# A change to a kernel

A Trainium2 kernel in raw Bass. Each change is traced through the code before it is run; then its result is given, and at the end why.

## The inputs

The reference program's inputs, by name, type and shape:

~~~text
x: float32 [12500, 16]
src: int32 [400000]
dst: int32 [400000]
edge_attr_8: float32 [400000, 8]
node_vec1: float32 [12500, 1]
L0_gnn_W1: float32 [16, 96]
L0_gnn_a_src1: float32 [3, 32]
L0_gnn_a_dst1: float32 [3, 32]
L0_gnn_b1: float32 [96]
L0_gnn_W2: float32 [96, 32]
L0_gnn_a_src2: float32 [1, 32]
L0_gnn_a_dst2: float32 [1, 32]
L0_gnn_b2: float32 [32]
L0_gnn_Wf: float32 [32, 16]
L0_gnn_bf: float32 [16]
L1_gnn_W1: float32 [16, 32]
L1_gnn_b1: float32 [32]
L1_gnn_gamma: float32 [32]
L1_gnn_beta: float32 [32]
L1_gnn_W2: float32 [32, 16]
L1_gnn_b2: float32 [16]
L2_gnn_W1: float32 [64, 32]
L2_gnn_b1: float32 [64]
L2_gnn_W2: float32 [16, 64]
L2_gnn_b2: float32 [16]
L3_gnn_W_msg_tp: float32 [16, 8, 16]
L3_gnn_W_msg_lin: float32 [16, 16]
L3_gnn_W_upd_tp: float32 [16, 16, 16]
L3_gnn_W_upd_lin: float32 [16, 16]
~~~

## The kernel

This version passes the check below. Parts that the changes do not touch are left out, as marked.

~~~python
import numpy as np
import concourse.bass as bass
from concourse import mybir
from contextlib import ExitStack
F32 = mybir.dt.float32
BF16 = mybir.dt.bfloat16
F16 = mybir.dt.float16
I32 = mybir.dt.int32
ALU = mybir.AluOpType
ACT = mybir.ActivationFunctionType
AX = mybir.AxisListType
P = 128
N, E = 12500, 400000
LANE = E // P
CH = 125
NCH = LANE // CH
# ... lines 17 to 23 stand in the diff
LS = NCH * SC
NT = 100
NP = NT * P
XT = 25
FULL, REST = N // P, N % P
D = 16
BE = 4
PC = 40
PARTS, PART_T = 2, mybir.dt.float32r
NB = PC // BE
PCH = CH - PC
MR = P // D
MJ = -(-NT // MR)
H1, C1 = 3, 32
C2 = 32
HID = 64
# ... lines 40 to 42 left out
class Chain:
    def __init__(self, eng, sem):
        self.eng, self.sem, self.n, self.base, self.starts = eng, sem, 0, [], []
# ... lines 46 to 48 left out
    def wait(self):
        self.eng.wait_ge(self.sem, sum(self.base[1:], self.base[0]) + self.n if self.base else self.n)
# ... lines 51 to 53 left out
    def enter(self, i, per):
        self.base.append(i * per)
        self.starts.append(self.n)
    def leave(self, count, per):
        assert self.n - self.starts[-1] == per, (self.n - self.starts[-1], per)
        self.n = self.starts.pop() + count * per
        self.base.pop()
def over_chunks(eng, body, chain=None, per=0):
    with eng.Fori(0, PAIRS) as j:
        if chain:
            chain.enter(j, 2 * per)
        body(2 * j, 0, j)
        body(2 * j + 1, 1, j)
        if chain:
            chain.leave(PAIRS, 2 * per)
    body(NCH - 1, 0, PAIRS)
# ... lines 70 to 73 left out
def bc(ap, shape, axis):
    return ap.unsqueeze(axis).to_broadcast(shape)
class Ctx:
    def __init__(self, nc, stack):
        self.nc, self.stack, self.count = nc, stack, 0
    def sb(self, name, shape, dt=F32):
        return self.stack.enter_context(self.nc.sbuf_tensor(name, shape, dt))[tuple(slice(None) for _ in shape)]
    def ps(self, name, shape, dt=F32):
        return self.stack.enter_context(self.nc.psum_tensor(name, shape, dt))[tuple(slice(None) for _ in shape)]
    def sem(self, name):
        sem = self.stack.enter_context(self.nc.semaphore(name))
        self.stack.callback(self.nc.sync.sem_clear, sem)
        return sem
    def pool_dma_sem(self, name):
        sem = self.stack.enter_context(self.nc.semaphore(name))
        self.stack.callback(self.nc.gpsimd.sem_clear, sem)
        self.stack.callback(self.nc.gpsimd.dma_reset, range(sem.num, sem.num + 1))
        return sem
    def dram(self, name, shape, dt=F32):
        return self.nc.dram_tensor(name, shape, dt).ap()
# ... lines 94 to 103 left out
        staged, transposed, copied, product, evacuated = (
            c.sem(name + s) for s in ("_staged", "_transposed", "_copied", "_product", "_evacuated"))
# ... lines 106 to 135 left out
                def transpose(n, b):
                    pe.wait_ge(staged, n + 1)
                    pe.nop(nofuse=True)
                    for g in range(GRP):
                        mm = pe.transpose(pT[b][:, g * P:(g + 1) * P], stage[b][:, g, :], k.ident[:, :])
                    mm.then_inc(transposed, 1)
# ... lines 142 to 191 left out
        shape = [P, NT, x.shape[2]]
# ... lines 193 to 207 left out
def store_nodes(k, name, parts, table):
    with ExitStack() as st:
        c = Ctx(k.nc, st)
        stored = c.sem(name + "_stored")
        with k.nc.Block() as block:
            @block.sync
            def _(s):
                at = 0
                view = table[0:NP, :].rearrange("(t p) f -> p t f", p=P)
                for part in parts:
                    w = part.shape[2]
                    s.dma_start(view[:, :, at:at + w], part).then_inc(stored, 16)
                    at += w
                s.wait_ge(stored, 16 * len(parts))
def vector_block(k, name, body):
    with ExitStack() as st:
        step = Ctx(k.nc, st).sem(name + "_step")
        with k.nc.Block() as block:
            @block.vector
            def _(v):
                body(v, Chain(v, step))
# ... lines 229 to 231 left out
        T = c.sb(name + "_T", [F, P])
# ... lines 233 to 235 left out
        out_sem, in_sem, step, shifted, back = (
            c.sem(name + s) for s in ("_out", "_in", "_step", "_shifted", "_back"))
        got, sent = c.pool_dma_sem(name + "_got"), c.pool_dma_sem(name + "_sent")
        buf, table = k.lanes[0:P, 0:F], k.carried[0:P + 1, 0:F]
# ... lines 240 to 276 left out
    tab = k.dram(name + "_tab", [NP, 3])
# ... lines 278 to 280 left out
        row = c.sb(name + "_row", [P, 3])
# ... lines 282 to 315 left out
        shape = [P, XT, F]
# ... lines 317 to 374 left out
def gather_column_loop(g, k, i, j, b, table, G, stage, staged, freed, credit, got, index, count=CH):
# ... lines 376 to 378 left out
    g.nop(nofuse=True)
# ... lines 380 to 391 left out
        loaded, made, step, whole_out = (t.sem(s) for s in ("su_loaded", "su_made", "su_step", "su_whole"))
# ... lines 393 to 512 left out
def scan_chunk(v, ch, data, keep, carry, F, op=ALU.mult, op1=ALU.add, at=0):
# ... lines 514 to 520 left out
    oh_lo = [c.sb(f"{name}_oh_lo{o}", [P, GRP, P], BF16) for o in range(2)]
    oh_hi = [c.sb(f"{name}_oh_hi{o}", [P, GRP, NT], BF16) for o in range(2)]
    acc = [c.ps(f"{name}_acc{o}", [P, 512]) for o in range(3)]
    cleared, ready, used, counted, zero_made, zeroed = (
        c.sem(name + s) for s in ("_cleared", "_ready", "_used", "_counted", "_zero_made", "_zeroed"))
# ... lines 526 to 532 left out
    def vector_first(v):
        v.memset(zeros[:, :], 0.0).then_inc(zero_made, 1)
        for o in range(2):
            v.memset(oh_lo[o][:, :, :], 0.0).then_inc(cleared, 1)
        v.wait_ge(cleared, 2)
    def vector(v, ch, i, q):
        at = bass.ds(i * CH + q * GRP, GRP)
        v.wait_ge(used, i * NG + q + 1)
        for o, (lo, hi) in enumerate(digits_of):
            v.tensor_tensor(oh_lo[o][:, :, :], bc(lo[:, at], [P, GRP, P], 2),
                            bc(k.iota[:, :], [P, GRP, P], 1), ALU.is_equal).then_inc(ready, 1)
            v.tensor_tensor(oh_hi[o][:, :, :], bc(hi[:, at], [P, GRP, NT], 2),
                            bc(k.iota[:, 0:NT], [P, GRP, NT], 1), ALU.is_equal).then_inc(ready, 1)
# ... lines 546 to 555 left out
    def tensor(pe, i, q, direct):
        pe.wait_ge(ready, (i * NG + q) * 4 + 4)
        for o in range(2):
            for g in range(GRP):
                mm = pe.matmul(acc[2 if o and direct else o][:, 0:NT], oh_lo[o][:, g, :], oh_hi[o][:, g, :], start=False, stop=True,
                               skip_group_check=True)
        mm.then_inc(used, 1)
# ... lines 563 to 565 left out
    def __init__(self, vector, tensor, steps, ranges, vector_first=None, vector_last=None, tensor_first=None,
                 scalar=None, tensor_rows=None):
        none = lambda eng: None
        self.vector, self.tensor, self.steps, self.ranges = vector, tensor, steps, ranges
        self.groups = sum(end - start for start, end, _ in ranges)
        self.vector_first, self.vector_last = vector_first or none, vector_last or none
        self.tensor_first, self.scalar, self.tensor_rows = tensor_first or none, scalar or none, tensor_rows
    def vector_groups(self, v, ch, i):
        v.nop(nofuse=True)
# ... lines 575 to 581 left out
        for start, end, direct in self.ranges:
# ... lines 583 to 589 left out
        S = [c.sb(f"{name}_S{b}", [P, CH, heads]) for b in range(2)]
# ... lines 591 to 639 left out
def gat_weigh(k, name, F, heads, edges, scans, first, carry):
    FX = F - heads
    FO = heads * FX + heads
# ... lines 643 to 797 left out
    def vector(v, ch, i, q):
        at = bass.ds(i * CH + q * GRP, GRP)
        ch(v.tensor_copy(src_f[:, :], k.src_i[:, at]))
        n = i * SG + (q - DG)
        v.wait_ge(rowed, n + 1)
        for g in range(GRP):
            ins = v.scalar_tensor_tensor(out=junk[g][:, :], in0=pB[:, 0:(g + 1) * P],
                                         scalar=src_f[:, g:g + 1], in1=k.earlier[:, (GRP - 1 - g) * P:],
                                         op0=ALU.is_equal, op1=ALU.mult, accum_out=k.cnt5[:, g:g + 1])
            ch.loose(ins)
        ch.wait()
        v.tensor_copy(k.rank[:, at], k.cnt5[:, :]).then_inc(used, 1)
        v.wait_ge(used, n + 2)
    def tensor(pe, i, q, direct):
        pe.wait_ge(used, i * SG + (q - DG) + 1)
        for g in range(GRP):
            at = bass.ds(i * CH + q * GRP + g, 1)
            pe.matmul(pB[:, g * P:(g + 1) * P], k.src_lo[:, at].to_broadcast([P, P]), k.ident_b[:, :],
                      start=True, stop=False)
            mm = pe.matmul(pB[:, g * P:(g + 1) * P], k.src_hi[:, at].to_broadcast([P, P]), k.ident128_b[:, :],
                           start=False, stop=True)
        mm.then_inc(rowed, 1)
# ... lines 820 to 824 left out
    table = k.free_place
    oh_lo = c.sb(name + "_oh_lo", [P, GRP, P], BF16)
    oh_hi = c.sb(name + "_oh_hi", [P, GRP, NT], BF16)
# ... lines 828 to 830 left out
    rowed, hot, hotT, looked, added, copied, ranked = (
        c.sem(name + s) for s in ("_rowed", "_hot", "_hotT", "_looked", "_added", "_copied", "_ranked"))
    def vector(v, ch, i, q):
        n = i * groups + (q - q0)
        at = bass.ds(i * CH + q * GRP, GRP)
# ... lines 836 to 858 left out
    def tensor(pe, i, q, direct):
        n = i * groups + (q - q0)
        pe.wait_ge(hotT, n + 1)
        pe.wait_ge(copied, n + 1)
        for g in range(GRP):
            mm = pe.matmul(pR[:, g * NT:(g + 1) * NT], loT[:, g, :], table[:, :], start=True, stop=True)
        mm.then_inc(looked, 1)
        for g in range(GRP):
            mm = pe.matmul(pT[:, 0:NT], oh_lo[:, g, :], oh_hi[:, g, :], start=False, stop=True,
                           skip_group_check=True)
        mm.then_inc(added, 1)
# ... lines 870 to 875 left out
def scatter_column_loop(g, k, i, j, b, view, M, stage, staged, ready, sent, parts=1):
# ... lines 877 to 889 left out
        turned = c.ps(name + "_turned", [PC, NCH * P])
        node = c.sb(name + "_node", [PC, NCH * P], I32)
        part = c.sb(name + "_part", [PC, NCH * P], I32)
        both = c.sb(name + "_both", [PC, 2, NCH * P], F16)
# ... lines 894 to 920 left out
class Match:
    def __init__(self, k, c, name, left):
        self.k = k
        self.part = [c.sb(f"{name}_part{n}", [P, MJ * MR, D], PART_T) for n in range(PARTS)]
        self.left = left
        self.row = c.sb(name + "_row", [P, 2, PC * P], F16)
        self.hot = [c.sb(f"{name}_hot{b}", [P, MJ, BE * P], PART_T) for b in range(2)]
        self.kept = [c.sb(f"{name}_kept{b}", [P, BE * P]) for b in range(2)]
        self.first = c.sb(name + "_first", [P, MJ])
        self.slot = c.sb(name + "_slot", [P, 1])
        self.slots = c.sb(name + "_slots", [P, MR])
        self.fold = c.sb(name + "_fold", [P, D])
        self.acc = [c.ps(f"{name}_acc{b}", [P, 512]) for b in range(2)]
# ... lines 934 to 945 left out
        for part in self.part:
            ch(v.tensor_scalar(part[:, NT:, :].rearrange("p r f -> p (r f)"), k.iota[:, 0:(MJ * MR - NT) * D], 0.0, None, ALU.mult))
        ch(v.tensor_copy(self.left[:, :, :], values))
        for part in self.part[0:PARTS - 1]:
# ... lines 950 to 959 left out
        at = slice(m * BE * P, (m + 1) * BE * P)
# ... lines 961 to 972 left out
    def multiply(self, pe, i, m):
        n = i * NB + m
        pe.wait_ge(self.heated, n * MJ + MJ)
        pe.wait_ge(self.masked, n + 1)
        for j in range(MJ):
            for part in range(PARTS):
                mm = pe.matmul(self.acc[m % 2][:, :],
# ... lines 980 to 982 left out
        mm.then_inc(self.multiplied, 1)
    def mask(self, v, i, m):
# ... lines 985 to 987 left out
        v.scalar_tensor_tensor(out=self.kept[m % 2][:, :], in0=self.row[:, 1, m * BE * P:(m + 1) * BE * P],
                               scalar=self.slot[:, 0:1], in1=self.acc[m % 2][:, :],
                               op0=ALU.is_equal, op1=ALU.mult).then_inc(self.masked, 1)
    def collapse(self, pe, i, m):
# ... lines 992 to 994 left out
        at = (m % 2) * 256
        for e in range(BE):
            mm = pe.matmul(self.out[:, at + e * D:at + (e + 1) * D], self.kept[m % 2][:, e * P:(e + 1) * P],
                           self.fold[:, :], start=True, stop=True)
        mm.then_inc(self.folded, 1)
    def empty(self, v, G, i, m):
        n = i * NB + m
        v.wait_ge(self.folded, n + 3)
        at = (m % 2) * 256
        v.tensor_copy(G[:, PCH + m * BE:PCH + (m + 1) * BE, :],
# ... lines 1005 to 1056 stand in the diff
        G = [c.sb(f"{name}_G{b}", [P, CH, F]) for b in range(2)]
        X = [c.sb(f"{name}_X{b}", [P, CH, F]) for b in range(2)]
        M = [c.sb(f"{name}_M{b}", [P, CH, F]) for b in range(2)]
# ... lines 1060 to 1063 left out
        T = c.sb(name + "_T", [P, CH, 2, D])
# ... lines 1065 to 1070 left out
        hid = c.sb(name + "_hid", [P, 2, GRP * P // 2])
# ... lines 1072 to 1078 stand in the diff
        free = [c.sem(f"{name}_free{b}") for b in range(2)]
# ... lines 1080 to 1086 left out
        HALF = GRP * P // 2
        with k.nc.Block() as block:
# ... lines 1089 to 1107 left out
            def _(v):
                for b in range(2):
# ... lines 1110 to 1116 stand in the diff
                def reflect(out, y, n):
                    tmp = T[:, :, 1, :]
# ... lines 1119 to 1122 left out
                def chunk(i, b, j, direct_before):
# ... lines 1124 to 1133 left out
                    def evacuate(q):
                        v.wait_ge(vectored, i * NG + q + 1)
                        v.tensor_tensor(V[:, bass.ds(q * GRP, GRP), :, :].rearrange("p c n d -> p c (n d)"),
                                        pV[:, 0:GRP * 2 * D].rearrange("p (c n) -> p c n", c=GRP),
                                        bc(b2[:, :], [P, GRP, 2 * D], 1), ALU.add).then_inc(evacuated, 1)
                    def group_dots(q):
                        at = bass.ds(q * GRP, GRP)
                        ch.loose(v.tensor_tensor(sq[:, :, 0:2, :], V[:, at, :, :], V[:, at, :, :], ALU.mult))
# ... lines 1142 to 1173 stand in the diff
                    v.wait_ge(evacuated, (i + 1) * NG)
                    group_dots(NG - 1)
                    lengths = dots[:, :, 0:2]
                    ch(v.tensor_scalar(lengths, lengths, 1e-24, None, ALU.max))
# ... lines 1178 to 1191 stand in the diff
                    v.tensor_tensor(O[:, :, :], A, bc(G[b][:, :, D], [P, CH, D], 2),
# ... lines 1193 to 1196 left out
                                                      ALU.mult, ALU.add))
# ... lines 1198 to 1204 stand in the diff
                    chunk(2 * j + 1, 1, j, True)
                    chunk(2 * j + 2, 0, j + 1, True)
# ... lines 1207 to 1214 stand in the diff
                def chunk(i, direct_before):
                    def transpose(n):
                        pe.wait_ge(paired, n + 1)
                        pe.nop(nofuse=True)
                        for g in range(GRP):
                            mm = pe.transpose(pT[:, g * P:(g + 1) * P],
                                              pair[:, g, :, :].rearrange("p n d -> p (n d)"), k.ident[:, :])
                        mm.then_inc(transposed, 1)
                    def hidden_layer(n):
                        pe.wait_ge(copied, n + 1)
                        for h in range(2):
                            mm = pe.matmul(pH[:, h, 0:HALF], w1[:, :], pairT[:, h, :], start=True, stop=True)
                        mm.then_inc(hidden, 1)
                    def vectors(n):
                        pe.wait_ge(relued, n + 1)
                        flat = hid[:, :, :].rearrange("p a q -> p (a q)")
                        for g in range(GRP):
# ... lines 1232 to 1250 stand in the diff
                    vectors(i * NG + (NG - 1))
                sums.tensor_first(pe)
                chunk(0, False)
                with pe.Fori(0, PAIRS) as j:
                    chunk(2 * j + 1, True)
                    chunk(2 * j + 2, True)
# ... lines 1257 to 1262 stand in the diff
                    a.wait_ge(transposed, n + 1)
                    a.activation(pairT[:, :, :].rearrange("p a q -> p (a q)"), pT[:, 0:GRP * P],
                                 ACT.Copy).then_inc(copied, 1)
                def relu(n):
                    a.wait_ge(hidden, n + 1)
                    a.activation(hid[:, :, :], pH[:, :, 0:HALF], ACT.Relu, bias=b1[:, 0:1]).then_inc(relued, 1)
# ... lines 1269 to 1276 left out
            def _(s):
# ... lines 1278 to 1280 left out
                def chunk(i, b, j, more):
                    s.wait_ge(scanned, i + 1)
                    s.dma_start(rows(scans)[:, cols(i), :], O[:, :, :]).then_inc(stored, 16)
# ... lines 1284 to 1293 left out
                s.wait_ge(stored, 16 * (NCH + 1))
def src_order_scan(k, name, messages, scans, carry, F, find_keep):
    with ExitStack() as st:
# ... lines 1297 to 1302 left out
        cleared, scanned, step, prevd, whole = (
            c.sem(name + s) for s in ("_cleared", "_scanned", "_step", "_prevd", "_whole"))
        extra = 3 if find_keep else 0
        with k.nc.Block() as block:
            @block.sync
            def _(s):
# ... lines 1309 to 1329 left out
                if find_keep:
                    s.wait_ge(whole, 1)
                    s.dma_start(k.by_src["whole_row"].rearrange("a p -> p a"), k.whole[:, :]).then_inc(whole, 16)
# ... lines 1333 to 1336 left out
            def _(v):
                ch = Chain(v, step)
                ch(v.memset(carry[:, 0:D], 0.0))
                if find_keep:
                    v.memset(prev[:, :], -1.0).then_inc(cleared, 1)
# ... lines 1342 to 1356 left out
                    v.wait_ge(scanned, i + 1)
# ... lines 1358 to 1364 stand in the diff
        A = [c.sb(f"{name}_A{b}", [P, CH, DE]) for b in range(2)]
        M = [c.sb(f"{name}_M{b}", [P, CH, D]) for b in range(2)]
        rstage = [c.sb(f"{name}_rstage{b}", [P, SC], I32) for b in range(2)]
        begin = c.sb(name + "_begin", [P, CH])
        outer = c.sb(name + "_outer", [P, GRP, D, DE])
# ... lines 1370 to 1376 stand in the diff
        loaded = [c.sem(f"{name}_loaded{b}") for b in range(2)]
        dfree, used, step, outered, transposed, copied, product, silued = (
# ... lines 1379 to 1381 left out
        with k.nc.Block() as block:
# ... lines 1383 to 1396 left out
            def _(v):
                ch = Chain(v, step)
                ch(v.memset(begin[:, :], 0.0))
                def chunk(i, b, j):
# ... lines 1401 to 1405 left out
                    def outer_products(q):
                        at = bass.ds(q * GRP, GRP)
                        v.wait_ge(transposed, i * NG + q + 1)
                        v.tensor_tensor(outer[:, :, :, :], bc(X[b][:, at, :], [P, GRP, D, DE], 3),
                                        bc(A[b][:, at, :], [P, GRP, D, DE], 2), ALU.mult).then_inc(outered, 1)
                    v.nop(nofuse=True)
                    with v.Fori(0, DG + 1) as q:
# ... lines 1413 to 1430 stand in the diff
                pe.sem_inc(transposed, 1)
                def transpose(n):
                    pe.wait_ge(outered, n + 1)
                    for g in range(GRP):
                        mm = pe.transpose(pT[:, g * P:(g + 1) * P],
                                          outer[:, g, :, :].rearrange("p i j -> p (i j)"), k.ident[:, :])
                    mm.then_inc(transposed, 1)
                def multiply(n):
                    pe.wait_ge(copied, n + 1)
                    for g in range(GRP):
                        mm = pe.matmul(pM[:, g * D:(g + 1) * D], outT[:, g * P:(g + 1) * P], w[:, :],
                                       start=True, stop=True)
                    mm.then_inc(product, 1)
                def chunk(i, b, j):
# ... lines 1445 to 1458 stand in the diff
                    a.wait_ge(mfree[b], j + 1)
                    a.wait_ge(dfree, i + 1)
                    a.nop(nofuse=True)
                    with a.Fori(0, NG) as q:
# ... lines 1463 to 1465 left out
                        a.wait_ge(product, n + 1)
                        a.activation(M[b][:, bass.ds(q * GRP, GRP), :],
                                     pM[:, 0:GRP * D].rearrange("p (g d) -> p g d", g=GRP), ACT.Silu,
                                     scale=norm).then_inc(silued, 1)
                over_chunks(a, chunk)
            @block.sync
            def _(s):
                def load(i, b):
                    s.dma_start(X[b][:, :, :], rows(table_view(k, D, E))[:, cols(i), :]).then_inc(loaded[b], 16)
                    s.dma_start(A[b][:, :, :], rows(attr)[:, cols(i), :]).then_inc(loaded[b], 16)
# ... lines 1476 to 1484 left out
def program(nc, x, src, dst, attr, w, out):
    with ExitStack() as st:
        k = Ctx(nc, st)
        k.src_i = k.sb("src_i", [P, LANE], I32)
        k.keep_d = k.sb("keep_d", [P, LANE])
# ... lines 1490 to 1506 stand in the diff
        k.by_src = new_order(k, "by_src")
        k.lanes = k.dram("lanes", [P, 51])
        k.spread_buf = k.dram("spread_buf", [SPREAD_SIZE])
        scan16 = k.dram("scan16", [E + P, D])
# ... lines 1511 to 1514 left out
        messages = k.dram("messages", [P * LS, D + 1])
        messages2 = k.dram("messages2", [P * LS, D])
        k.rank = k.sb("rank", [P, LANE], I32)
        k.src_lo, k.src_hi = (k.sb(n, [P, LANE], BF16) for n in ("src_lo", "src_hi"))
# ... lines 1519 to 1524 stand in the diff
                digits(k, "ds", k.src_i, k.src_lo, k.src_hi)
            match_rows(k, "mr")
            with ExitStack() as s2:
                k.h2 = Ctx(nc, s2).sb("h2", [P, NT, C2 + 2])
                gat1(k, w, dst, carry, first, y)
# ... lines 1530 to 1537 stand in the diff
# ... lines 1538 to 1554 left out
def gat1(k, w, dst, carry, first, y):
    nc = k.nc
    F = D + H1
    edges = k.dram("edges1", [P, LANE * F])
    maxes, scans = k.dram("maxes1", [E + P, H1]), k.dram("scans1", [E + P, H1 * D + H1])
    tab, stab = k.dram("tab1", [NP, F]), k.dram("stab1", [NP, 2 * H1])
    h2 = k.h2
    with ExitStack() as st:
        c = Ctx(nc, st)
        w1 = c.sb("g1_w1", [D, H1 * C1])
# ... lines 1565 to 1567 left out
        b1 = c.sb("g1_b1", [P, H1 * C1])
        w2 = c.sb("g1_w2", [H1 * C1, C2 + 2])
# ... lines 1570 to 1607 left out
        FO = H1 * D + H1
# ... lines 1609 to 1660 left out
def gat2(k, w, carry, first, y):
    nc = k.nc
    F = C2 + 1
    edges = k.dram("edges2", [P, LANE * F])
    maxes, scans = k.dram("maxes2", [E + P, 1]), k.dram("scans2", [E + P, F])
    tab, stab = k.dram("tab2", [NP, F]), k.dram("stab2", [NP, 2])
    with ExitStack() as st:
        c = Ctx(nc, st)
        b2 = c.sb("g2_b2", [P, C2])
# ... lines 1670 to 1695 left out
def root_inverse(k, name, src, out, floor):
    with ExitStack() as st:
        c = Ctx(k.nc, st)
        t = c.sb(name + "_t", [P, NT])
        ready, rooted, done = c.sem(name + "_ready"), c.sem(name + "_rooted"), c.sem(name + "_done")
        with k.nc.Block() as block:
            @block.vector
            def _(v):
                v.tensor_scalar(t[:, :], src, floor, None, ALU.max).then_inc(ready, 1)
                v.wait_ge(rooted, 1)
                v.reciprocal(out, t[:, :]).then_inc(done, 1)
            @block.scalar
            def _(a):
                a.wait_ge(ready, 1)
                a.activation(t[:, :], t[:, :], ACT.Sqrt).then_inc(rooted, 1)
def gcn(k, w, carry, y, scan16, tab16, tab16b):
    nc = k.nc
    HG = 32
# ... lines 1714 to 1716 left out
        w1, w2 = c.sb("c_w1", [D, HG]), c.sb("c_w2", [HG, D])
        b1, gamma, beta = (c.sb(n, [P, HG]) for n in ("c_b1", "c_gamma", "c_beta"))
        b2 = c.sb("c_b2", [P, D])
        dinv = c.sb("c_dinv", [P, NT])
        xs = c.sb("c_xs", [P, NT, D])
        agg = c.sb("c_agg", [P, NT, D])
# ... lines 1723 to 1739 left out
        half = SG // 2 + 1
# ... lines 1741 to 1754 left out
def batch_norm_relu(k, name, h, b1, gamma, beta, HG):
    with ExitStack() as st:
        c = Ctx(k.nc, st)
        t = c.sb(name + "_t", [P, NT, HG])
        part = c.sb(name + "_part", [P, HG])
# ... lines 1760 to 1763 left out
        shape = [P, NT, HG]
        with k.nc.Block() as block:
# ... lines 1766 to 1776 left out
            def _(v):
# ... lines 1778 to 1794 left out
# ... lines 1795 to 1801 stand in the diff
        c = Ctx(nc, st)
        w1 = c.sb("s_w1", [2 * D, 2, HID])
# ... lines 1804 to 1812 stand in the diff
            (w1[0:2 * D, 0, :], W1.rearrange("h i -> i h")),
            (w1[0:D, 1, :], W1[:, D:2 * D].rearrange("h i -> i h")),
            (w1[D:2 * D, 1, :], W1[:, 0:D].rearrange("h i -> i h")),
            (b1[0:HID, :], w["L2_gnn_b1"].rearrange("(h a) -> h a", a=1)),
            (b1[HID:2 * HID, :], w["L2_gnn_b1"].rearrange("(h a) -> h a", a=1)),
            (w2[0:HID, 0, :], W2.rearrange("o h -> h o")),
# ... lines 1819 to 1834 stand in the diff
        first_src_f = c.sb("s_first_src_f", [P, 1])
        load_small(k, "sf", [(first_src_f[:, :], rows(messages, LS)[:, 0, D:D + 1])])
# ... lines 1837 to 1839 left out
        lane_carries(k, "sq", carry[:, 0:D], D, k.by_src, ALU.add, scan16)
        extract(k, "sw", scan16, k.by_src, y, D, ALU.add)
# ... lines 1842 to 1854 stand in the diff
    norm_upd = 1.0 / float(np.float32(np.sqrt(D * D)))
    with ExitStack() as st:
        c = Ctx(nc, st)
        wm = c.sb("p_wm", [P, D])
# ... lines 1859 to 1865 stand in the diff
            (wu[:, 0, :], w["L3_gnn_W_upd_tp"][0:D // 2].rearrange("i j h -> (i j) h")),
            (wu[:, 1, :], w["L3_gnn_W_upd_tp"][D // 2:D].rearrange("i j h -> (i j) h")),
# ... lines 1868 to 1874 stand in the diff
        vector_block(k, "pj", lambda v, ch: ch(v.tensor_tensor(y[:, :, :], y[:, :, :], direct[:, :, :], ALU.add)))
        node_linear(k, "pn", y, wl[:, :], agg, D, D)
# ... lines 1877 to 1879 left out
        for half in range(2):
# ... lines 1881 to 1889 left out
        with ExitStack() as s3:
            c3 = Ctx(nc, s3)
            summed, silued = c3.sem("pa_summed"), c3.sem("pa_silued")
            with nc.Block() as block:
# ... lines 1894 to 1897 left out
                def _(a):
                    a.wait_ge(summed, 1)
                    a.activation(u[:, :, :], u[:, :, :], ACT.Silu, scale=norm_upd).then_inc(silued, 1)
# ... lines 1901 to 1927 left out
~~~

## The check

Each version is built for the chip and then run in the instruction-level simulator with its race detector on. The run must end, and the outputs must be finite and agree with the reference within bounds. A version can fail by a data race, a semaphore race, a deadlock, NaN or inf, wrong values, a read of memory that it has not written, or a refusal by the build. The simulator fills memory that was never written with NaN and refuses most reads of bytes that still belong to an earlier tile.

## Change 1, to the kernel above

~~~diff
--- before.py
+++ after.py
@@ -17,7 +17,7 @@
 PAIRS = NCH // 2
 GRP = 5
 NG = CH // GRP
-DG = 4
+DG = 12
 DC = DG * GRP
 SG = NG - DG
 SC = SG * GRP
@@ -1005,52 +1005,92 @@
                       self.out[:, at:at + BE * D].rearrange("p (e f) -> p e f", f=D)).then_inc(self.emptied, 1)
 class DirectSums:
     BANKS = 4
-    def __init__(self, c, name, wide):
-        self.wide = wide
-        self.oh_lo = [c.sb(f"{name}_ohl{b}", [P, P]) for b in range(2)]
-        self.oh_hi = [c.sb(f"{name}_ohh{b}", [P, NT]) for b in range(2)]
+    def __init__(self, k, c, name, total):
+        self.k, self.total = k, total
+        self.hot = [c.sb(f"{name}_hot{b}", [P, MJ * P], PART_T) for b in range(2)]
+        self.spot = [c.sb(f"{name}_spot{b}", [P, PARTS, MR, D], PART_T) for b in range(2)]
+        self.part = c.sb(name + "_part", [P, DC, PARTS, D], PART_T)
+        self.slot_hot = c.sb(name + "_slot_hot", [P, DC, MR])
+        self.row = c.sb(name + "_row", [P, DC])
+        self.slot = c.sb(name + "_slot", [P, DC])
+        self.slot_i = c.sb(name + "_slot_i", [P, DC], I32)
+        self.count = c.sb(name + "_count", [P, MJ * P], F16)
         self.acc = c.ps(name + "_acc", [P, self.BANKS, 512])
-        self.made, self.added, self.hot, self.out_sem = (
-            c.sem(name + s) for s in ("_made", "_added", "_hot", "_outs"))
-        self.w = NT // self.BANKS
-    def vector_first(self, v):
+        self.cleared, self.made, self.added, self.moved, self.turned, self.out_sem = (
+            c.sem(name + s) for s in ("_cleared", "_made", "_added", "_moved", "_turned", "_outs"))
+        self.w = MJ * P // self.BANKS
+    def vector_first(self, v, ch):
+        k = self.k
+        for j in range(MJ):
+            ch(v.tensor_scalar(self.count[:, j * P:(j + 1) * P], k.iota[:, :], float(j * P), None, ALU.add))
         for b in range(2):
-            v.memset(self.wide[b][:, :, :], 0.0).then_inc(self.hot, 1)
-            v.memset(self.oh_lo[b][:, :], 0.0).then_inc(self.hot, 1)
-        v.wait_ge(self.hot, 4)
+            v.tensor_scalar(self.hot[b][:, :], self.count[:, :], 0.0, None, ALU.mult).then_inc(self.cleared, 1)
+            v.tensor_scalar(self.spot[b][:, :, :, :].rearrange("p n r f -> p (n r f)"),
+                            self.count[:, 0:PARTS * P], 0.0, None, ALU.mult).then_inc(self.cleared, 1)
+        v.wait_ge(self.cleared, 4)
     def tensor_first(self, pe):
-        pe.wait_ge(self.hot, 4)
+        pe.wait_ge(self.cleared, 4)
         for b in range(2):
             self.products(pe, b, b == 0)
     def products(self, pe, b, start):
-        for q in range(self.BANKS):
-            mm = pe.matmul(self.acc[:, q, 0:self.w * D], self.oh_lo[b][:, :],
-                           self.wide[b][:, q * self.w:(q + 1) * self.w, :].rearrange("p t d -> p (t d)"),
-                           start=start, stop=True, skip_group_check=True)
+        for n in range(PARTS):
+            for q in range(self.BANKS):
+                mm = pe.matmul(self.acc[:, q, 0:self.w], self.spot[b][:, n, :, :].rearrange("p r f -> p (r f)"),
+                               self.hot[b][:, q * self.w:(q + 1) * self.w],
+                               start=start and n == 0, stop=True, skip_group_check=True)
         mm.then_inc(self.added, 1)
-    def vector(self, v, k, M, i, d, b):
+    PREPARED = 8
+    def prepare(self, v, ch, M, i):
+        k = self.k
+        at = bass.ds(i * CH, DC)
+        values = M[:, 0:DC, 0:D]
+        ch(v.tensor_copy(self.part[:, :, 0, :], values))
+        ch(v.tensor_tensor(self.part[:, :, 1, :], values, self.part[:, :, 0, :], ALU.subtract))
+        ch(v.tensor_scalar(self.slot_i[:, :], k.src_i[:, at], 7, MR - 1, ALU.logical_shift_right, ALU.bitwise_and))
+        ch(v.tensor_copy(self.slot[:, :], self.slot_i[:, :]))
+        ch(v.tensor_tensor(self.slot_hot[:, :, :], bc(self.slot[:, :], [P, DC, MR], 2),
+                           bc(k.iota[:, 0:MR], [P, DC, MR], 1), ALU.is_equal))
+        ch(v.tensor_tensor(self.row[:, :], k.src_hi[:, at], self.slot[:, :], ALU.subtract))
+        ch(v.tensor_scalar(self.row[:, :], self.row[:, :], float(P // MR), None, ALU.mult))
+        ch(v.tensor_tensor(self.row[:, :], self.row[:, :], k.src_lo[:, at], ALU.add))
+    def vector(self, v, i, d, b):
         m = i * DC + d
-        at = bass.ds(i * CH + d, 1)
+        at = bass.ds(d, 1)
         v.wait_ge(self.added, m + 1)
-        v.tensor_tensor(self.oh_lo[b][:, :], k.iota[:, :], k.src_lo[:, at].to_broadcast([P, P]),
+        v.tensor_scalar(self.hot[b][:, :], self.count[:, :], self.row[:, at], None,
                         ALU.is_equal).then_inc(self.made, 1)
-        v.tensor_tensor(self.oh_hi[b][:, :], k.iota[:, 0:NT], k.src_hi[:, at].to_broadcast([P, NT]),
-                        ALU.is_equal).then_inc(self.hot, 1)
-        v.wait_ge(self.hot, m + 5)
-        v.tensor_tensor(self.wide[b][:, :, :], bc(self.oh_hi[b][:, :], [P, NT, D], 2),
-                        M[:, bass.ds(d, 1), 0:D].to_broadcast([P, NT, D]), ALU.mult).then_inc(self.made, 1)
+        shape = [P, PARTS, MR, D]
+        v.tensor_tensor(self.spot[b][:, :, :, :],
+                        self.slot_hot[:, at, :].unsqueeze(3).to_broadcast(shape),
+                        self.part[:, at, :, :].rearrange("p a n f -> p (a n) f").unsqueeze(2).to_broadcast(shape),
+                        ALU.mult).then_inc(self.made, 1)
     def tensor(self, pe, i, d, b):
         pe.wait_ge(self.made, (i * DC + d) * 2 + 2)
         self.products(pe, b, False)
     def vector_last(self, v, out):
         v.wait_ge(self.added, NCH * DC + 2)
         for q in range(self.BANKS):
-            v.tensor_copy(out[:, q * self.w:(q + 1) * self.w, :],
-                          self.acc[:, q, 0:self.w * D].rearrange("p (t d) -> p t d", d=D)).then_inc(self.out_sem, 1)
+            v.tensor_copy(self.total[:, q * self.w:(q + 1) * self.w],
+                          self.acc[:, q, 0:self.w]).then_inc(self.moved, 1)
+        for j in range(MJ):
+            n = min(MR, NT - j * MR)
+            v.wait_ge(self.turned, j + 1)
+            v.tensor_copy(out[:, j * MR:j * MR + n, :].rearrange("p r f -> p (r f)"),
+                          self.acc[:, j // 4, (j % 4) * P:(j % 4) * P + n * D]).then_inc(self.out_sem, 1)
+    def tensor_last(self, pe):
+        pe.wait_ge(self.moved, self.BANKS)
+        for j in range(MJ):
+            pe.transpose(self.acc[:, j // 4, (j % 4) * P:(j % 4 + 1) * P], self.total[:, j * P:(j + 1) * P],
+                         self.k.ident[:, :]).then_inc(self.turned, 1)
 def release_messages(g, b, j, sent, mfree):
     g.wait_ge(sent[b], (j + 1) * (16 * SC))
     g.nop(nofuse=True).then_inc(mfree[b], 1)
-def sheaf_edges(k, name, table, scans, messages, first, carry, w1, b1, w2, b2, direct, wide):
+ROUNDS, STEPS, PER_STEP = 5, 4, (3, 3, 3, 3)
+def direct_columns(m, n):
+    start = sum(PER_STEP[0:n])
+    return [(m * sum(PER_STEP) + d, d % 2) for d in range(start, start + PER_STEP[n])]
+assert ROUNDS * sum(PER_STEP) == DC and sum(PER_STEP) % 2 == 0 and ROUNDS * STEPS < NG - 1
+def sheaf_edges(k, name, table, scans, messages, first, carry, w1, b1, w2, b2, direct):
     F = D + 1
     with ExitStack() as st:
         c = Ctx(k.nc, st)
@@ -1072,7 +1112,7 @@
         both = c.ps(name + "_pTV", [P, 1024])
         pT, pV = both[0:2 * D, 0:GRP * P], both[:, GRP * P:GRP * P + GRP * 2 * D]
         pH = c.ps(name + "_pH", [P, 2, 512])
-        sums = DirectSums(c, name + "d", wide)
+        sums = DirectSums(k, c, name + "d", T[:, :, :, :].rearrange("p c n d -> p (c n d)")[:, 0:MJ * P])
         staged = [c.sem(f"{name}_staged{b}") for b in range(2)]
         rstaged = [c.sem(f"{name}_rstaged{b}") for b in range(2)]
         got = [c.pool_dma_sem(f"{name}_got{b}") for b in range(2)]
@@ -1110,7 +1150,7 @@
                     v.sem_inc(free[b], 1)
                 ch = Chain(v, step)
                 ch(v.memset(carry[:, 0:D], 0.0))
-                sums.vector_first(v)
+                sums.vector_first(v, ch)
                 def take_off(out, y, n, part):
                     ch(v.tensor_tensor(T[:, :, 1, :], V[:, :, n, :], bc(part, [P, CH, D], 2), ALU.mult))
                     ch(v.tensor_tensor(out, y, T[:, :, 1, :], ALU.subtract))
@@ -1142,32 +1182,25 @@
                         ch.loose(v.tensor_tensor(sq[:, :, 2, :], V[:, at, 0, :], G[b][:, at, 0:D], ALU.mult))
                         ch(v.tensor_tensor(sq[:, :, 3, :], V[:, at, 1, :], X[b][:, at, 0:D], ALU.mult))
                         ch(v.tensor_reduce(dots[:, at, :], sq[:, :, :, :], axis=AX.X, op=ALU.add))
-                    def spread_column(d, half):
-                        if direct_before:
-                            sums.vector(v, k, M[1 - b], i - 1, d, half)
-                    def group_step(q, half=None):
+                    def group_step(q, direct=()):
                         v.wait_ge(transposed, i * NG + q + 1)
                         pair_group(q + 1)
                         v.wait_ge(evacuated, i * NG + q)
                         group_dots(q - 1)
-                        if half is not None:
-                            spread_column(q, half)
+                        for d, half in direct:
+                            sums.vector(v, i - 1, d, half)
                         evacuate(q)
                     pair_group(0)
                     v.wait_ge(transposed, i * NG + 1)
                     pair_group(1)
-                    spread_column(0, 0)
                     evacuate(0)
-                    with v.Fori(0, DC // 2 - 1) as m:
-                        ch.enter(m, 10)
-                        group_step(2 * m + 1, 1)
-                        group_step(2 * m + 2, 0)
-                        ch.leave(DC // 2 - 1, 10)
-                    group_step(DC - 1, 1)
-                    with v.Fori(DC, NG - 1) as q:
-                        ch.enter(q - DC, 5)
+                    with v.Fori(0, ROUNDS) as m:
+                        ch.enter(m, 5 * STEPS)
+                        for n in range(STEPS):
+                            group_step(STEPS * m + (n + 1), direct_columns(m, n) if direct_before else ())
+                        ch.leave(ROUNDS, 5 * STEPS)
+                    for q in range(ROUNDS * STEPS + 1, NG - 1):
                         group_step(q)
-                        ch.leave(NG - 1 - DC, 5)
                     v.wait_ge(evacuated, i * NG + (NG - 1))
                     group_dots(NG - 2)
                     evacuate(NG - 1)
@@ -1178,14 +1211,15 @@
                     ch(v.reciprocal(lengths, lengths))
                     ch(v.tensor_scalar(lengths, lengths, 2.0, None, ALU.mult))
                     ch(v.tensor_tensor(dots[:, :, 2:4], dots[:, :, 2:4], lengths, ALU.mult))
-                    if direct_before:
-                        v.wait_ge(sums.made, i * (2 * DC))
                     A = T[:, :, 0, :]
                     v.wait_ge(mfree[b], j + 1)
                     take_off(A, X[b][:, :, 0:D], 1, dots[:, :, 3])
                     reflect(A, A, 0)
                     ch(v.tensor_tensor(M[b][:, :, 0:D], A, bc(X[b][:, :, D], [P, CH, D], 2), ALU.mult))
                     v.tensor_copy(M[b][:, :, D], k.src_i[:, cols(i)]).then_inc(messaged, 1)
+                    if direct_before:
+                        v.wait_ge(sums.made, i * (2 * DC))
+                    sums.prepare(v, ch, M[b], i)
                     v.wait_ge(stored, (i + 1) * 16)
                     take_off(A, G[b][:, :, 0:D], 0, dots[:, :, 2])
                     reflect(A, A, 1)
@@ -1198,7 +1232,7 @@
                     ch.wait()
                     v.tensor_copy(carry[:, 0:D], O[:, CH - 1, :]).then_inc(scanned, 1)
                     v.wait_ge(scanned, i + 1)
-                per = 2 + F + 1 + 5 * NG + 4 + 2 * (2 + 5) + 1 + D
+                per = 2 + F + 1 + 5 * NG + 4 + 2 * (2 + 5) + 1 + D + sums.PREPARED
                 chunk(0, 0, 0, False)
                 with v.Fori(0, PAIRS) as j:
                     ch.enter(j, 2 * per)
@@ -1207,8 +1241,8 @@
                     ch.leave(PAIRS, 2 * per)
                 v.nop(nofuse=True)
                 with v.Fori(0, DC // 2) as m:
-                    sums.vector(v, k, M[0], NCH - 1, 2 * m, 0)
-                    sums.vector(v, k, M[0], NCH - 1, 2 * m + 1, 1)
+                    sums.vector(v, NCH - 1, 2 * m, 0)
+                    sums.vector(v, NCH - 1, 2 * m + 1, 1)
                 sums.vector_last(v, direct)
             @block.tensor
             def _(pe):
@@ -1232,19 +1266,19 @@
                             mm = pe.matmul(pV[:, g * 2 * D:(g + 1) * 2 * D], flat[:, g * P:(g + 1) * P], w2[:, :],
                                            start=True, stop=True)
                         mm.then_inc(vectored, 1)
-                    def group_step(q, d=None, half=0):
+                    def group_step(q, direct=()):
                         hidden_layer(i * NG + q)
                         transpose(i * NG + q + 1)
-                        if d is not None:
+                        for d, half in direct:
                             sums.tensor(pe, i - 1, d, half)
                         pe.wait_ge(copied, i * NG + q + 2)
                         vectors(i * NG + q)
                     transpose(i * NG)
                     group_step(0)
-                    with pe.Fori(0, DC // 2) as m:
-                        for half in range(2):
-                            group_step(2 * m + (1 + half), 2 * m + half if direct_before else None, half)
-                    with pe.Fori(DC + 1, NG - 1) as q:
+                    with pe.Fori(0, ROUNDS) as m:
+                        for n in range(STEPS):
+                            group_step(STEPS * m + (n + 1), direct_columns(m, n) if direct_before else ())
+                    for q in range(ROUNDS * STEPS + 1, NG - 1):
                         group_step(q)
                     hidden_layer(i * NG + (NG - 1))
                     pe.wait_ge(evacuated, i * NG + (NG - 1))
@@ -1257,6 +1291,7 @@
                 with pe.Fori(0, DC // 2) as m:
                     sums.tensor(pe, NCH - 1, 2 * m, 0)
                     sums.tensor(pe, NCH - 1, 2 * m + 1, 1)
+                sums.tensor_last(pe)
             @block.scalar
             def _(a):
                 def copy(n):
@@ -1358,7 +1393,7 @@
                 over_chunks(v, chunk, ch, D + extra)
                 if find_keep:
                     v.tensor_reduce(k.whole[:, :], k.keep_s[:, :], axis=AX.X, op=ALU.min).then_inc(whole, 1)
-def product_edges(k, name, attr, messages, first, w, direct, wide):
+def product_edges(k, name, attr, messages, first, w, direct):
     with ExitStack() as st:
         c = Ctx(k.nc, st)
         X = [c.sb(f"{name}_X{b}", [P, CH, D]) for b in range(2)]
@@ -1370,7 +1405,7 @@
         outT = c.sb(name + "_outT", [P, GRP * P])
         pT = c.ps(name + "_pT", [P, 1024])
         pM = c.ps(name + "_pM", [P, 512])
-        sums = DirectSums(c, name + "d", wide)
+        sums = DirectSums(k, c, name + "d", c.sb(name + "_total", [P, MJ * P]))
         rstaged = [c.sem(f"{name}_rstaged{b}") for b in range(2)]
         sent = [c.pool_dma_sem(f"{name}_sent{b}") for b in range(2)]
         mfree = [c.sem(f"{name}_mfree{b}") for b in range(2)]
@@ -1413,18 +1448,21 @@
                         outer_products(q)
                     v.wait_ge(silued, i * NG + DG)
                     v.nop(nofuse=True)
-                    with v.Fori(0, DC // 2) as m:
-                        outer_products(2 * m + (DG + 1))
-                        sums.vector(v, k, M[b], i, 2 * m, 0)
-                        outer_products(2 * m + (DG + 2))
-                        sums.vector(v, k, M[b], i, 2 * m + 1, 1)
+                    v.wait_ge(sums.made, i * (2 * DC))
+                    sums.prepare(v, ch, M[b], i)
+                    v.nop(nofuse=True)
+                    with v.Fori(0, DG // 2) as m:
+                        for half in range(2):
+                            outer_products(2 * m + (DG + 1 + half))
+                            for d in range(half * GRP, (half + 1) * GRP):
+                                sums.vector(v, i, 2 * GRP * m + d, d % 2)
                     v.wait_ge(sums.made, (i + 1) * (2 * DC))
                     v.wait_ge(outered, (i + 1) * NG)
                     v.sem_inc(dfree, 1)
                     v.sem_inc(used, 1)
                 v.sem_inc(dfree, 2)
-                sums.vector_first(v)
-                over_chunks(v, chunk, ch, 2 + D + 1)
+                sums.vector_first(v, ch)
+                over_chunks(v, chunk, ch, 2 + D + 1 + sums.PREPARED)
                 sums.vector_last(v, direct)
             @block.tensor
             def _(pe):
@@ -1445,14 +1483,16 @@
                     with pe.Fori(0, DG + 1) as q:
                         transpose(i * NG + q)
                         multiply(i * NG + q)
-                    with pe.Fori(0, DC // 2) as m:
+                    with pe.Fori(0, DG // 2) as m:
                         for half in range(2):
                             n = i * NG + 2 * m + (DG + 1 + half)
                             transpose(n)
-                            sums.tensor(pe, i, 2 * m + half, half)
+                            for d in range(half * GRP, (half + 1) * GRP):
+                                sums.tensor(pe, i, 2 * GRP * m + d, d % 2)
                             multiply(n)
                 sums.tensor_first(pe)
                 over_chunks(pe, chunk)
+                sums.tensor_last(pe)
             @block.scalar
             def _(a):
                 def chunk(i, b, j):
@@ -1490,17 +1530,10 @@
         k.ident = k.sb("ident", [P, P])
         k.iota = k.sb("iota", [P, P])
         k.part = k.sb("part", [P, 1])
-        k.before = k.sb("before", [P, P])
-        k.ones = k.sb("ones", [P, P])
-        k.ident_b = k.sb("ident_b", [P, P], BF16)
-        k.ident128_b = k.sb("ident128_b", [P, P], BF16)
-        k.earlier = k.sb("earlier", [P, GRP * P])
-        k.node_mask = k.sb("node_mask", [P, NT])
         k.whole = k.sb("whole", [P, 1])
         k.first_dst = k.sb("first_dst", [P, 1], I32)
         k.cnt5 = k.sb("cnt5", [P, GRP])
         k.x = k.sb("x", [P, NT, D])
-        y = k.sb("y", [P, NT, D])
         carry = k.sb("carry", [P, 51])
         first = k.sb("first", [P, SPREAD_F])
         k.by_dst = new_order(k, "by_dst")
@@ -1519,6 +1552,11 @@
         k.src_direct = k.sb("src_direct", [P, NT])
         with ExitStack() as s12:
             c = Ctx(nc, s12)
+            k.before, k.ones = (c.sb(n, [P, P]) for n in ("before", "ones"))
+            k.ident_b, k.ident128_b = (c.sb(n, [P, P], BF16) for n in ("ident_b", "ident128_b"))
+            k.earlier = c.sb("earlier", [P, GRP * P])
+            k.node_mask = c.sb("node_mask", [P, NT])
+            y = c.sb("y", [P, NT, D])
             with ExitStack() as s0:
                 k.dst_i = Ctx(nc, s0).sb("dst_i", [P, LANE], I32)
                 setup(k, x, src, dst)
@@ -1530,8 +1568,8 @@
                 gat2(k, w, carry, first, y)
             gcn(k, w, carry, y, scan16, tab16, tab16b)
         k.keep_s = k.sb("keep_s", [P, LS])
-        sheaf(k, w, carry, first, y, scan16, messages)
-        product(k, w, carry, first, y, scan16, messages2, attr)
+        sheaf(k, w, carry, first, scan16, messages)
+        product(k, w, carry, first, scan16, messages2, attr)
         stored = k.sem("out_stored")
         with nc.Block() as block:
             @block.sync
@@ -1795,7 +1833,7 @@
                 ch(v.tensor_tensor(h[:, :, :], h[:, :, :], bc(var[:, :], shape, 1), ALU.mult))
                 ch(v.tensor_tensor(h[:, :, :], h[:, :, :], bc(beta[:, :], shape, 1), ALU.add))
                 ch(v.tensor_scalar(h[:, :, :], h[:, :, :], 0.0, None, ALU.max))
-def sheaf(k, w, carry, first, y, scan16, messages):
+def sheaf(k, w, carry, first, scan16, messages):
     nc = k.nc
     tab = k.dram("tab5", [NP, D + 1])
     with ExitStack() as st:
@@ -1804,9 +1842,8 @@
         b1 = c.sb("s_b1", [2 * HID, 1])
         w2 = c.sb("s_w2", [2 * HID, 2, D])
         b2 = c.sb("s_b2", [P, 2 * D])
-        xd = c.sb("s_xd", [P, NT, D + 1])
+        scale = c.sb("s_scale", [P, NT])
         direct = c.sb("s_direct", [P, NT, D])
-        agg = c.sb("s_agg", [P, NT, D])
         vector_block(k, "sz", lambda v, ch: ch(v.memset(w2[:, :, :], 0.0)))
         W1, W2 = w["L2_gnn_W1"], w["L2_gnn_W2"]
         load_small(k, "sl", [
@@ -1819,16 +1856,22 @@
             (w2[HID:2 * HID, 1, :], W2.rearrange("o h -> h o")),
             (b2[:, 0:D], row_bc(w["L2_gnn_b2"])), (b2[:, D:2 * D], row_bc(w["L2_gnn_b2"]))])
         def degrees(v, ch):
-            ch(v.tensor_copy(xd[:, :, 0:D], k.x[:, :, :]))
-            ch(v.tensor_tensor(xd[:, :, D], k.by_dst["count"][:, :], k.by_src["count"][:, :], ALU.add))
-            ch(v.tensor_tensor(xd[:, :, D], xd[:, :, D], k.src_direct[:, :], ALU.add))
+            ch(v.tensor_tensor(scale[:, :], k.by_dst["count"][:, :], k.by_src["count"][:, :], ALU.add))
+            ch(v.tensor_tensor(scale[:, :], scale[:, :], k.src_direct[:, :], ALU.add))
         vector_block(k, "sd", degrees)
-        root_inverse(k, "sr", xd[:, :, D], xd[:, :, D], 1e-5)
-        store_nodes(k, "st", [xd[:, :, :]], tab)
-        spread(k, "sp", xd, D + 1, tab, first[:, 0:D + 1])
+        root_inverse(k, "sr", scale[:, :], scale[:, :], 1e-5)
+        with ExitStack() as s2:
+            xd = Ctx(nc, s2).sb("s_xd", [P, NT, D + 1])
+            def with_scale(v, ch):
+                ch(v.tensor_copy(xd[:, :, 0:D], k.x[:, :, :]))
+                ch(v.tensor_copy(xd[:, :, D], scale[:, :]))
+            vector_block(k, "sj", with_scale)
+            store_nodes(k, "st", [xd[:, :, :]], tab)
+            spread(k, "sp", xd, D + 1, tab, first[:, 0:D + 1])
         sheaf_edges(k, "se", tab, scan16, messages, first, carry,
                     w1[:, :, :].rearrange("p a h -> p (a h)"), b1, w2[:, :, :].rearrange("p a h -> p (a h)"), b2,
-                    direct, (y, agg))
+                    direct)
+        y, agg = (c.sb(n, [P, NT, D]) for n in ("s_y", "s_agg"))
         lane_carries(k, "sc", carry[:, 0:D], D, k.by_dst, ALU.add, scan16)
         extract(k, "sx", scan16, k.by_dst, agg, D, ALU.add)
         first_src = c.sb("s_first_src", [P, 1], I32)
@@ -1842,13 +1885,13 @@
         def residual(v, ch):
             ch(v.tensor_tensor(y[:, :, :], y[:, :, :], agg[:, :, :], ALU.add))
             ch(v.tensor_tensor(y[:, :, :], y[:, :, :], direct[:, :, :], ALU.add))
-            ch(v.tensor_tensor(y[:, :, :], y[:, :, :], bc(xd[:, :, D], [P, NT, D], 2), ALU.mult))
+            ch(v.tensor_tensor(y[:, :, :], y[:, :, :], bc(scale[:, :], [P, NT, D], 2), ALU.mult))
             ch(v.tensor_tensor(y[:, :, :], y[:, :, :], k.x[:, :, :], ALU.add))
             ch(v.tensor_scalar(y[:, :, :], y[:, :, :], 0.0, None, ALU.max))
             ch(v.tensor_tensor(y[:, :, :], y[:, :, :], k.x[:, :, :], ALU.add))
         vector_block(k, "sv", residual)
         layer_norm(k, "sy", y, k.x)
-def product(k, w, carry, first, y, scan16, messages, attr):
+def product(k, w, carry, first, scan16, messages, attr):
     nc = k.nc
     tab = k.dram("tab6", [NP, D])
     norm_lin = 1.0 / float(np.float32(np.sqrt(D)))
@@ -1859,7 +1902,7 @@
         wl = c.sb("p_wl", [D, D])
         wu = c.sb("p_wu", [P, 2, D])
         wo = c.sb("p_wo", [D, D])
-        agg = c.sb("p_agg", [P, NT, D])
+        y, agg = (c.sb(n, [P, NT, D]) for n in ("p_y", "p_agg"))
         direct = c.sb("p_direct", [P, NT, D])
         load_small(k, "pl", [
             (wm[:, :], w["L3_gnn_W_msg_tp"].rearrange("i j h -> (i j) h")), (wl[:, :], w["L3_gnn_W_msg_lin"]),
@@ -1868,7 +1911,7 @@
             (wo[:, :], w["L3_gnn_W_upd_lin"])])
         store_nodes(k, "pt", [k.x[:, :, :]], tab)
         spread(k, "pp", k.x, D, tab, first[:, 0:D])
-        product_edges(k, "pe", attr, messages, first, wm, direct, (y, agg))
+        product_edges(k, "pe", attr, messages, first, wm, direct)
         src_order_scan(k, "ps", messages, scan16, carry, D, False)
         lane_carries(k, "pc", carry[:, 0:D], D, k.by_src, ALU.add, scan16)
         extract(k, "px", scan16, k.by_src, y, D, ALU.add)
~~~

### Trace

1. Hunks in order.
 - DG 4→12: DC=60, SG=13, SC=65, LS=1625.
 - `DirectSums` is rewritten: float32r `hot`, `spot`, `part`; helpers `row`, `slot`, `slot_hot`, `count`; PSUM `acc` of 4 banks; semaphores `cleared`, `made`, `added`, `moved`, `turned`; new `prepare` and `tensor_last`.
 - `direct_columns` gives 5 rounds of 4 steps of 3 columns.
 - `sheaf_edges`: `total` aliases T; the DVE and PE loops are regrouped; the `made` wait moves down before `prepare`; `per` gains 8.
 - `product_edges`: own `total`, five columns per group, `prepare` after the `silued` wait.
 - `program`, `sheaf`, `product`: constants and y move to narrower scopes; `scale` replaces column D of xd.

2. Constants. MR=128//16=8, MJ=ceil(100/8)=13, MJ*P=1664, w=416. A slice of 416 fp32 is 1664 bytes, below 2 KiB. ROUNDS*12=60=DC, and 20<24, so the assert holds.

3. Does the new index map reach the right node? For t=src>>7, slot=t&7 and row=(t-slot)*16+lo=(t//8)*128+lo. `count` runs 0..1663, exact in F16 (below 2048). The matmul puts slot*16+f on partitions and row on columns. Transposing block j gives [lo, slot*16+f], copied to `out[:, j*8...]`. For j=12, n=min(8,4)=4, so 64 columns. The map is right.

4. Precision: `part[...,0]` is the rounded value and `part[...,1]` the remainder, both multiplied by one-hot data. Both matmul operands are float32r, as in Match. In `spot`, [P,1,8,1] and [P,2,1,16] broadcast to [P,2,8,16], three free dimensions, the rank that `outer_products` also uses.

5. Are the first accumulations sound? `cleared` gets 2 increments per b, four in all. `products(0, True)` uses start only for n=0 on each bank, then n=1 adds; later matmuls have start False. The PSUM page of the Trainium skill says the first clears the bank's bits and later ones add. Inputs were zeroed. Closed.

6. Is each double buffer free? Initial products bring `added` to 2. Column m waits for m+1: m=0 needs 1, m=1 needs 2, m=2 needs 3, which is column 0 done. Last column m=1499 needs 1500. PE waits for made 2m+2. 60 is even, so parity carries across chunks; product's 10m+d has parity d%2.

7. Is single-buffered `part` overwritten early? Sheaf chunk i waits for made >= i*120 before `prepare`: every vector product of chunk i-1 is complete. For i=1 that is 120, for i=24 it is 2880. Product waits similarly at its start, and `silued` >= i*NG+12 covers 60 columns. M is now read only inside `prepare`, whose operations are chained, so moving the wait past M's rewrite is harmless.

8. Chain counts: `prepare` has eight `ch` calls, matching PREPARED. Steps 1..20 give 100 and 21..23 give 15; the same 23 steps existed before (the old loops covered q=1..23). `enter(m, 20)` matches four steps of 5.

9. Can DVE and PE block each other in sheaf? At step q, DVE makes pair q+1, dots, three columns, then waits for `vectored`. PE does hidden q, transpose q+1, three columns, then vectors q. Column d+2 on DVE needs PE's column d, which precedes vectors(q). Both run q=1..20 with columns and 21..23 without. In product, both do outer/transpose n, then five columns. No cycle.

10. Storage. Sheaf PSUM: 2+2+4=8 banks. T has 125*2*16=4000 floats, enough for 1664, and its last DVE uses are behind chain waits. The printed SBUF growth is partly offset by scoped names; the total cannot be formed. `scale` is written by `degrees` and `root_inverse` before `with_scale`. Printed uses of `k.earlier` and `k.ident_b` lie in the ranking code; the uses of `k.before` and `k.ones` are left out.

11. The tail. DVE copies four banks to `total`, incrementing `moved` to 4. PE runs `pe.wait_ge(self.moved, self.BANKS)` once, so overwriting the old sums is ordered. Then PE issues thirteen transposes, each only with `.then_inc(self.turned, 1)` and no wait in between.

12. Is the DVE read of block j kept apart from PE's next write? DVE does `v.wait_ge(self.turned, j + 1)` and reads `acc[:, j // 4, (j % 4) * P:...]`. For j=0: after turned=1 DVE reads bank 0, columns 0..127. PE goes straight on to j=1, writing bank 0, columns 128..255, then j=2 and j=3 in bank 0. Nothing makes transpose 1 wait for that copy, and the copy waits only for turned 1, not 4. The columns are disjoint, but both accesses cover all partitions of the same bank.

13. Middle and end trips: j=5 read in bank 1 faces transposes 6 and 7 in bank 1; j=10 in bank 2 faces transpose 11. j=12 is alone in bank 3. The PSUM page of the Trainium skill says a TensorE write and a VectorE read in one bank and quadrant at once raise PSUM_COLLISION, disjoint columns included, and asks for semaphores by bank. Elsewhere the kernel waits for `copied` q+2 before `vectors`, which keeps PE's write to pV off the bank where ScalarE reads pT's tail. No such wait stands in `tensor_last`.

14. Weighing: indices, counts, buffers and loop order close. The left-out constant uses and the SBUF total remain small unknowns. The unordered same-bank write and read in the tail is met at the end of `sheaf_edges`, before product runs, and its first pair can overlap as soon as turned reaches 1. The forecast is a PSUM bank conflict between PE's transposes and DVE's copies.

Verdict before the run: it fails with a data race (chance of passing: 22 in 100).

### Result

The version failed with a data race.

~~~text
PsumBankConflict: PSUM bank conflict (core 0): DVE READ(sed_acc) and the earlier PE WRITE(sed_acc) both use PSUM bank 4, partitions 0-31, and nothing orders them: the earlier instruction is PE instruction #50131 and engine DVE is only synchronized with PE instructions through #50128.
Prior Instruction I-22808 :  PE Matmult out=[dt.float32@sed_acc_set+384:[[2048, 128], [1, 128]]] in=[dt.float32@ident_set:[[128, 128], [1, 128]], dt.float32@se_T_set+384:[[4000, 128], [1, 128]]] start_tensor_calc=True stop_tensor_calc=True is_transpose=True tile_size=(128, 128) tile_position=(0, 0)  update:S[sed_turned]++1
Current Instruction I-21708 : DVE TensorCopy wait:S[sed_turned]>=1 out=[dt.float32@s_direct_set:[[1600, 128], [1, 128]]] in=[dt.float32@sed_acc_set:[[2048, 128], [1, 128]]]  update:S[sed_outs]++1
~~~

## Trying a fix

Step 12 found it: PE #50131, `se_T_set+384` into `sed_acc_set+384`, is transpose j=3; #50128 is j=0, all that the DVE's `sed_turned` >= 1 covers before it reads bank 4. Each copy must wait for its bank's last transpose; the one shared `vector_last` also serves `product_edges`.

~~~diff
--- before.py
+++ after.py
@@ -1075,5 +1075,5 @@
         for j in range(MJ):
             n = min(MR, NT - j * MR)
-            v.wait_ge(self.turned, j + 1)
+            v.wait_ge(self.turned, min(MJ, (j // 4 + 1) * 4))
             v.tensor_copy(out[:, j * MR:j * MR + n, :].rearrange("p r f -> p (r f)"),
                           self.acc[:, j // 4, (j % 4) * P:(j % 4) * P + n * D]).then_inc(self.out_sem, 1)
~~~

The waits become 4, 8, 12 and 13, so each bank is fully transposed before its first copy, and PE never returns to it. PE waits only for `moved` to reach 4, which precedes these waits, so no deadlock arises. Later increments of `turned` follow the counted ones in PE order. No storage or count changes. The remaining risk is a fault in `product_edges` or in the numeric results, which the stop at the end of `sheaf_edges` left unchecked. Chance of passing: 85 in 100.

The patched version passed the check.

The pass confirms that waits of 4, 8, 12 and 13 on `turned` satisfy the detector and that build, race checks and values hold through `product_edges`; the patched version was not run on a chip. The patch cures the fault: each copy starts only after its bank's last transpose. The "must" in the try is too strict: making PE hold each later transpose into a bank until the copy before it is done would also keep the two accesses apart. It gives up overlap of copies and transposes inside one bank, and keeps it between different banks. No other printed place needs mending.

## Why change 1 failed

The rule that decides the case is in the PSUM page of the Trainium skill: a TensorE write and a VectorE read must be kept apart by bank and 32-partition quadrant, and disjoint columns do not help. Before the change, `vector_last` read `acc` only after `v.wait_ge(self.added, NCH * DC + 2)`, the count of all products, and PE wrote these banks no more. A chip is exposed to the same fault: where the two accesses overlap in time, the page reports PSUM_COLLISION with status 1004 and mostly wrong data for the colliding read (this kernel was not run there).

The trace in hindsight. The forecast was right, and steps 11 and 12 decided it. Step 7 is false in "M is now read only inside `prepare`": M is also a parameter of `scatter_column_loop`, whose body and calls are left out, and `release_messages` waits on `sent[b]` before raising `mfree[b]`, which `v.wait_ge(mfree[b], j + 1)` checks before the rewrite. Its "at its start" is also wrong if it means product's chunk: that wait on `made` stands after the first loop of outer products and the `silued` wait, directly before `prepare`, which is early enough. Step 3 rested on the left-out `digits`, and step 10 on left-out uses and an unformed space total. The patched version's pass settles those doubts for the simulator and build.

To carry over. When one engine writes several slices of a PSUM bank and another drains them slice by slice, check that every write and every read in the same bank and quadrant are ordered, in one direction or the other. Either the read waits for the last of the writes, or each later write waits for the read; a wait for the write of the read's own columns alone is not enough.
